# A change to a kernel

A Trainium2 kernel in raw Bass. Each change is traced through the code before it is run; then its result is given, and at the end why.

## The inputs

The reference program's inputs, by name, type and shape:

~~~text
L0_attn_x: float32 [8, 256, 128]
L0_attn_wq: float32 [1024, 128]
L0_attn_w_kv_down: float32 [64, 128]
L0_attn_w_k_up: float32 [1024, 64]
L0_attn_w_v_up: float32 [1024, 64]
L0_attn_wo: float32 [128, 1024]
L0_ffn_gate_w: float32 [128, 8]
L0_ffn_gate_b: float32 [8]
L0_ffn_w1: float32 [8, 128, 512]
L0_ffn_b1: float32 [8, 512]
L0_ffn_w2: float32 [8, 512, 128]
L0_ffn_b2: float32 [8, 128]
~~~

## The kernel

This version passes the check below. Parts that the changes do not touch are left out, as marked.

~~~python
from contextlib import ExitStack
import numpy as np
import concourse.bass as bass
from concourse import mybir
F32 = mybir.dt.float32
F32R = mybir.dt.float32r
BF16 = mybir.dt.bfloat16
I32 = mybir.dt.int32
U32 = mybir.dt.uint32
ALU = mybir.AluOpType
ACT = mybir.ActivationFunctionType
X_AXIS = mybir.AxisListType.X
P = 128
B, S, C = 8, 256, 128
NT = B * S // P
TPB = S // P
H, HD = 16, 64
HALF = HD // 2
LAT = 64
NG = 4
HPG = H // NG
NP = H // 2
NI = 2 * NG
E, FF = 8, 512
FB = FF // P
TOP_K = 2
NR = NT + E - 2
B1W = E * FF // P
BW = B1W + E * C // P
LN_EPS = 1e-5
NEG = -1e30
SW = P + S
def host_constants():
    f = np.float32
    inv = (f(1.0) / f(10000.0) ** (np.arange(0, HD, 2, dtype=f) / f(HD))).astype(f)
    ang = np.arange(S, dtype=f)[None, :] * np.tile(inv, HPG)[:, None]
# ... lines 37 to 49 left out
def wait(eng, s, v):
    if not isinstance(v, int) or v > 0:
        eng.wait_ge(s, v)
def build(nc, x, wqT, w_downT, w_kupT, w_vup, woT, gate_w, gate_b, w1, b1, w2, b2,
          c_rot, c_ident, c_mask, c_before, c_expert, c_excl, c_incl, c_tile, out):
    with ExitStack() as ctx:
        def sb(name, shape, dt=F32):
            return ctx.enter_context(nc.sbuf_tensor(name, shape, dt))
        def sem(name):
            return ctx.enter_context(nc.semaphore(name))
        bank = [ctx.enter_context(nc.psum_tensor(f"bank{i}", [P, 512], F32)) for i in range(8)]
        s_bank, t_bank, j_bank, o_bank, y_bank = bank[0:2], bank[2:4], bank[4:6], bank[6], bank[7]
        sorted_x = nc.dram_tensor("sorted_x", [NR * P, C], F32).ap()
        sorted_g = nc.dram_tensor("sorted_g", [NR * P, C], F32).ap()
# ... lines 64 to 78 left out
        ones16 = sb("ones16", [P, P], BF16)
        pos = sb("pos", [P, NT], U32)
        tile_e = sb("tile_e", [1, NR], I32)
        w1_sb = sb("w1_sb", [C, E * FF])
        w2_sb = sb("w2_sb", [P, FB, E, C])
# ... lines 84 to 100 left out
        def start_tensors():
            with ExitStack() as ph:
                t = {}
                for name, shape, dt in (
# ... lines 105 to 107 left out
                        ("gw", [C, E], F32), ("gw_h", [C, E], F32R), ("gw_l", [C, E], F32R), ("gb", [P, E], F32),
                        ("cex", [P, NT, E], F32), ("cexcl", [P, E, E], F32), ("cincl", [P, E, E], F32),
                        ("ctile", [1, NR, E], F32), ("cbef", [P, P], F32), ("cbef16", [P, P], BF16),
                        ("halfneg", [P, NT], F32), ("zeros", [P, C], F32),
                        ("st6", [P, NT, 6], F32), ("mv", [P, NT, 2], F32), ("veps", [P, NT], F32),
                        ("rstd", [P, NT], F32), ("lg", [P, NT, E], F32), ("top", [P, NT, E], F32),
                        ("topi", [P, NT, E], U32), ("topf", [P, NT, 2], F32), ("estar", [P, NT], F32),
                        ("hot", [P, NT, E], F32), ("hot16", [P, NT, E], BF16), ("cnt_i", [P, E], I32),
                        ("tiles_i", [P, E], I32), ("tiles_f", [P, E], F32), ("prod", [P, 2, E, E], F32),
                        ("excl", [P, E], F32), ("incl", [P, E], F32), ("base", [P, E], F32),
                        ("rank", [P, NT, E], F32), ("rank2", [P, NT, E], F32), ("posf", [P, NT], F32),
                        ("cmp", [1, NR, E], F32), ("tef", [1, NR], F32),
                        ("bias_in", [P, BW], F32), ("bias_rest", [P, 2, BW], F32), ("bias_parts", [P, 3, BW], BF16)):
                    t[name] = ph.enter_context(nc.sbuf_tensor(name, shape, dt))
                return t
        T = start_tensors()
        T["wq_in"] = w1_sb[:, 0:H * HD]
        T["wkup"] = w1_sb[:, H * HD:2 * H * HD]
        T["lgT"] = w1_sb[0:E, 2 * H * HD:2 * H * HD + NT * P]
        xsT = sb("xsT", [P, 2, P])
        hid = sb("hid", [P, 2, FF])
        hidT = sb("hidT", [P, 2, FB, P])
        xs = sb("xs", [P, 2, C])
        z = sb("z", [P, NR, C])
        NC_IN = 6
        x_in = [sem(f"x_in{q}") for q in range(4)]
# ... lines 134 to 145 left out
        dve_step = sem("dve_step")
# ... lines 147 to 159 left out
        latT_done = sem("latT_done")
        latT_high = sem("latT_high")
        latT_low = sem("latT_low")
        lat_turned = sem("lat_turned")
        lat_copied = sem("lat_copied")
        hot_ready = sem("hot_ready")
        cnt_done = sem("cnt_done")
        pos_ready = sem("pos_ready")
        tile_ready = sem("tile_ready")
        bias_step = sem("bias_step")
        bias_split = sem("bias_split")
        scattered = sem("scattered")
        proj_done = sem("proj_done")
        rope_done = sem("rope_done")
        staged_ready = sem("staged_ready")
        qk_in = [sem(f"qk_in{i}") for i in range(NG)]
        scores_done = sem("scores_done")
        masked_ready = sem("masked_ready")
        exp_done = sem("exp_done")
        rden_ready = sem("rden_ready")
        probs_ready = sem("probs_ready")
        probsT_done = sem("probsT_done")
        probsT_high = sem("probsT_high")
# ... lines 183 to 205 left out
        def program(eng, start, body, finish, experts):
# ... lines 207 to 214 left out
            finish(B - 1)
        def over_tiles(eng, step):
            step(-1, 1)
            step(0, 0)
# ... lines 219 to 224 left out
        def has(t, lead):
            return not isinstance(t, int) or 0 <= t + lead < NR
        def at(b, *which):
            return isinstance(b, int) and b in which
        def after(b, h):
            return (b, h + 1) if h + 1 < H else (b + 1, 0)
        def by_pool(b):
            return not at(b, 0, 1)
        block = ctx.enter_context(nc.Block())
        @block.sync
        def _(sp):
            def place(b, g):
# ... lines 237 to 239 left out
                for hh in range(HPG):
                    for half in range(2):
                        to = HD * (hh % 2) + HALF * half
                        sp.dma_start(qk_sb[to:to + HALF, :, 2 * g + hh // 2, :],
                                     staged[HALF * hh:HALF * (hh + 1), g % 2, half]).then_inc(qk_in[g], 16)
            def start():
                sp.sem_inc(out_done, 16)
                xv = x.rearrange("b (n p) c -> p (b n) c", p=P)
                def rows_in(q):
                    n = slice(q * NT // 4, (q + 1) * NT // 4)
                    sp.dma_start(x_sb[:, n, :], xv[:, n, :]).then_inc(x_in[q], 16)
                rows_in(0)
                sp.dma_start(T["wdnT"][:], w_downT).then_inc(wd_in, 16)
                sp.dma_start(T["gw"][:], gate_w).then_inc(wd_in, 16)
                sp.dma_start(ident[:], c_ident).then_inc(id_in, 16)
                sp.dma_start(T["wq_in"][:], wqT).then_inc(wq_in, 16)
                sp.dma_start(T["wkup"][:], w_kupT).then_inc(wk_in, 16)
                rows_in(1)
                sp.dma_start(rot[:], c_rot).then_inc(m_in, 16)
                sp.dma_start(T["wv_sb"][:], w_vup).then_inc(w_in, 16)
                sp.dma_start(T["wo_sb"][:], woT).then_inc(w_in, 16)
                for q in range(2, 4):
                    rows_in(q)
                for dst, src in (("cex", c_expert), ("cexcl", c_excl), ("cincl", c_incl),
                                 ("cbef", c_before), ("ctile", c_tile[0:1]),
                                 ("gb", gate_b.rearrange("(a e) -> a e", a=1).broadcast_to([P, E]))):
                    sp.dma_start(T[dst][:], src).then_inc(c_in, 16)
                sp.dma_start(mask[:, 0:P], c_mask).then_inc(m_in, 16)
                sp.dma_start(mask[:, 2 * P:3 * P], c_mask).then_inc(m_in, 16)
                sp.dma_start(T["bias_in"][:, 0:B1W], b1.rearrange("e (q f) -> (e q) f", f=B1W)).then_inc(fb_in, 16)
                sp.dma_start(T["bias_in"][:, B1W:BW], b2.rearrange("e (q f) -> (e q) f", f=BW - B1W)).then_inc(fb_in, 16)
                sp.wait_ge(zero_ready, 1)
                sp.dma_start(sorted_x.rearrange("(j p) c -> p j c", p=P),
                             T["zeros"][:].unsqueeze(1).broadcast_to([P, NR, C])).then_inc(zero_out, 16)
                for g in range(NG):
                    place(0, g)
                sp.wait_ge(wsplit_low, 4)
                sp.wait_ge(lg_done, 1)
                sp.dma_start(w1_sb[:].rearrange("p (e f) -> p e f", e=E), w1.rearrange("e c f -> c e f")).then_inc(f_in, 16)
                for k in range(FB):
                    sp.dma_start(w2_sb[:, k], w2.rearrange("e (k p) c -> k p e c", p=P)[k]).then_inc(f_in, 16)
                sp.wait_ge(bias_split, 1)
                for i in range(3):
                    sp.dma_start(b1_sb[i:i + 1, :].rearrange("a (p f) -> a p f", f=B1W),
                                 T["bias_parts"][:, i, 0:B1W]).then_inc(fb_spread, 16)
                    sp.dma_start(b2_sb[i:i + 1, :].rearrange("a (p f) -> a p f", p=P),
                                 T["bias_parts"][:, i, B1W:BW]).then_inc(fb_spread, 16)
            def store(b):
                ov = out.rearrange("b (n p) c -> b p n c", p=P)[bass.ds(b, 1)].rearrange("a p n c -> (a p) n c")
                sp.dma_start(ov, res[:]).then_inc(out_done, 16)
            def body(b, last):
                if not at(b, 0):
                    place(b, NG - 1)
                if not at(b, 0, 1):
                    sp.wait_ge(res_ready, b - 1)
                    sp.sem_inc(store_turn, 1)
                    store(b - 1)
                if not last:
                    for g in range(NG - 1):
                        place(b + 1, g)
                else:
                    sp.wait_ge(res_ready, B - 1)
                    store(0)
            def finish(b):
                if b == B - 1:
                    sp.wait_ge(res_ready, B)
                    store(b)
            def experts():
                sp.wait_ge(scattered, 16 * NT)
                def load(t, i):
                    wait(sp, xsT_done, t - 1)
                    sp.dma_start(xs[:, i, :], sorted_x[bass.ds(t * P, P), :]).then_inc(xs_in[i], 16)
                load(0, 0)
                load(1, 1)
                with sp.Fori(1, NR // 2) as m:
                    for i in range(2):
                        load(2 * m + i, i)
                for q in range(2):
                    n = slice(q * NR // 2, (q + 1) * NR // 2)
                    sp.wait_ge(g_ready, q + 1)
                    sp.dma_start(sorted_g.rearrange("(j p) c -> p j c", p=P)[:, n, :], z[:, n, :]).then_inc(g_out, 16)
# ... lines 321 to 323 left out
        def _(pool):
            def rotated(b, n):
                pool.wait_ge(rope_done, NI * b + n + 1)
                g = n // 2
                if g >= 2:
                    pool.wait_ge(qk_in[g - 2], 128 * b + 128)
                else:
                    wait(pool, qk_in[g + 2], 128 * b)
                pool.tensor_tensor(staged[:, g % 2, :, n % 2, :], rot_out[:, n % 2, :, 0:S], rot_out[:, n % 2, :, S:2 * S],
                                   op=ALU.add).then_inc(staged_ready, 1)
            def scale(b, h):
                pool.wait_ge(rden_ready, H * b + h + 1)
                wait(pool, probsT_done, H * b + h - 1)
                pool.sem_inc(scale_turn, 1)
                for i, c in enumerate(rows):
                    m = pool.tensor_scalar(probs[:, h % 2, c], pexp[:, h % 4, c], rden[:, h % 4, i:i + 1], 1.0,
                                           ALU.mult, ALU.mult)
                m.then_inc(probs_ready, 1)
            def split_biases():
                parts, rest = T["bias_parts"], T["bias_rest"]
                pool.wait_ge(fb_in, 32)
                pool.tensor_copy(parts[:, 0, :], T["bias_in"][:]).then_inc(bias_step, 1)
                pool.wait_ge(bias_step, 1)
                pool.tensor_tensor(rest[:, 0, :], T["bias_in"][:], parts[:, 0, :], op=ALU.subtract).then_inc(bias_step, 1)
                pool.wait_ge(bias_step, 2)
                pool.tensor_copy(parts[:, 1, :], rest[:, 0, :]).then_inc(bias_step, 1)
                pool.wait_ge(bias_step, 3)
                pool.tensor_tensor(rest[:, 1, :], rest[:, 0, :], parts[:, 1, :], op=ALU.subtract).then_inc(bias_step, 1)
                pool.wait_ge(bias_step, 4)
                pool.tensor_copy(parts[:, 2, :], rest[:, 1, :]).then_inc(bias_split, 1)
            def scatter(n):
                if n == 0:
                    pool.wait_ge(zero_out, 16)
                    pool.wait_ge(pos_ready, 1)
                pool.indirect_dma_start(
                    out=sorted_x, out_offset=bass.IndirectOffsetOnAxis(ap=pos[:, n:n + 1], axis=0),
                    in_=xn[:, n, :], in_offset=None).then_inc(scattered, 16)
            def gather(n):
                if n == 0:
                    pool.wait_ge(scattered, 16 * NT)
                    pool.wait_ge(g_out, 32)
                pool.indirect_dma_start(
                    out=gate[:, n, :], out_offset=None, in_=sorted_g,
                    in_offset=bass.IndirectOffsetOnAxis(ap=pos[:, n:n + 1], axis=0)).then_inc(g_in, 16)
            def start():
                pool.memset(T["zeros"][:], 0.0).then_inc(zero_ready, 1)
                pool.memset(mask[:, P:2 * P], 0.0)
                pool.memset(lat[:].bitcast(F32), 0.0)
                pool.memset(T["halfneg"][:], -0.5).then_inc(zero_ready, 1)
                pool.wait_ge(zero_ready, 2)
                def rstd(q):
                    n = slice(q * NT // 4, (q + 1) * NT // 4)
                    pool.wait_ge(var_ready, q + 1)
                    pool.tensor_tensor(T["rstd"][:, n], T["veps"][:, n], T["halfneg"][:, n],
                                       op=ALU.pow).then_inc(rstd_ready, 1)
                rstd(0)
                rstd(1)
                for n in range(NI):
                    if n in (2, 4):
                        rstd(n // 2 + 1)
                    rotated(0, n)
                split_biases()
            def body(b, last):
                for h in range(H):
                    if not (last and h == H - 1) and by_pool(after(b, h)[0]):
                        scale(*after(b, h))
                    if h == 1 and not at(b, 0):
                        rotated(b, NI - 1)
                    if h % 2 and h > 1 and not last:
                        rotated(b + 1, (h - 3) // 2)
                    if at(b, 0, 1) and h >= 4:
                        for n in ((2 * h - 8, 2 * h - 7) if h < 8 else (h,)):
                            (scatter, gather)[b](n)
            program(pool, start, body, lambda b: None, lambda: None)
        @block.vector
        def _(dve):
            step = [0]
            def then(ins):
                step[0] += 1
                ins.then_inc(dve_step, 1)
                dve.wait_ge(dve_step, step[0])
            def rotate(b, n, r):
                if r == 0:
                    dve.wait_ge(proj_done, NI * b + n + 1)
                    wait(dve, staged_ready, NI * b + n - 1)
                m = dve.tensor_tensor(rot_out[:, n % 2, r, :], j_bank[n % 2][:], rot[:, r, :], op=ALU.mult)
                if r == 1:
                    m.then_inc(rope_done, 1)
            def row_max(b, h):
                for i, c in enumerate(rows):
                    t = dve.tensor_tensor_reduce(masked[:, h % 2, c], s_bank[h % 2][:, c], mask[:, c], -1.0, -NEG * 1e8,
                                                 ALU.add, ALU.min, negmax[:, h % 2, i:i + 1])
                t.then_inc(masked_ready, 1)
            def denominators(b, h, ahead=True):
                dve.wait_ge(exp_done, H * b + h + 1)
                if ahead:
                    dve.wait_ge(scores_done, H * b + h + 3)
                dve.reciprocal(rden[:, h % 4, :], rowsum[:, h % 4, :]).then_inc(rden_ready, 1)
            def probs_low(b, h):
                dve.wait_ge(probsT_high, H * b + h + 1)
                dve.tensor_tensor(probsT[:, h % 2, 1, :], t_bank[h % 2][:, 0:SW], probsT[:, h % 2, 0, :].bitcast(F32),
                                  op=ALU.subtract).then_inc(probsT_ready, 1)
            def stats(q):
                dve.wait_ge(x_in[q], 16)
                n4 = range(q * NT // 4, (q + 1) * NT // 4)
                for n in n4:
                    last = dve.bn_stats(T["st6"][:, n, :], x_sb[:, n, :])
                then(last)
                for n in n4:
                    last = dve.bn_aggr(T["mv"][:, n, :], T["st6"][:, n, :])
                then(last)
                n = slice(q * NT // 4, (q + 1) * NT // 4)
                dve.tensor_scalar(T["veps"][:, n], T["mv"][:, n, 1], LN_EPS, None, ALU.add).then_inc(var_ready, 1)
            def normalise(q):
                dve.wait_ge(rstd_ready, q + 1)
                for n in range(q * NT // 4, (q + 1) * NT // 4):
                    dve.tensor_scalar(xn[:, n, :], x_sb[:, n, :], T["mv"][:, n, 0:1], T["rstd"][:, n:n + 1],
                                      ALU.subtract, ALU.mult).then_inc(xn_ready, 1)
            def turned_low(q):
                dve.wait_ge(xT_high, q + 1)
                c = slice(q * 512, (q + 1) * 512)
                dve.tensor_tensor(xnT_l[:, c], bank[q][:], xnT_h[:, c].bitcast(F32), op=ALU.subtract).then_inc(xT_low, 1)
            def route_top():
                hot, top, topi = T["hot"], T["top"], T["topi"]
                dve.wait_ge(lg_done, 1)
                then(dve.tensor_tensor(T["lg"][:], y_bank[:, 0:NT * E].rearrange("p (n e) -> p n e", e=E),
                                       T["gb"][:].unsqueeze(1).broadcast_to([P, NT, E]), op=ALU.add))
                for n in range(NT):
                    last = dve.max(top[:, n, :], T["lg"][:, n, :])
                then(last)
            def route_index():
                hot, top, topi = T["hot"], T["top"], T["topi"]
                for n in range(NT):
                    last = dve.max_index(topi[:, n, :], top[:, n, :], T["lg"][:, n, :])
                then(last)
                then(dve.tensor_copy(T["topf"][:], topi[:, :, 0:2]))
                then(dve.tensor_reduce(T["estar"][:], T["topf"][:], X_AXIS, ALU.max))
                then(dve.tensor_tensor(hot[:], T["cex"][:], T["estar"][:].unsqueeze(2).broadcast_to([P, NT, E]),
                                       op=ALU.is_equal))
                dve.tensor_copy(T["hot16"][:], hot[:]).then_inc(hot_ready, 1)
            def route_place():
                dve.wait_ge(cnt_done, 1)
                then(dve.tensor_scalar(T["cnt_i"][:], y_bank[:, 256:256 + E], float(P - 1), None, ALU.add))
                then(dve.tensor_scalar(T["tiles_i"][:], T["cnt_i"][:], 7, None, ALU.arith_shift_right))
                then(dve.tensor_copy(T["tiles_f"][:], T["tiles_i"][:]))
                tb = T["tiles_f"][:].unsqueeze(1).broadcast_to([P, E, E])
                prod, base, rank = T["prod"], T["base"], T["rank"]
                dve.tensor_tensor(prod[:, 0], T["cexcl"][:], tb, op=ALU.mult)
                then(dve.tensor_tensor(prod[:, 1], T["cincl"][:], tb, op=ALU.mult))
                dve.tensor_reduce(T["excl"][:], prod[:, 0], X_AXIS, ALU.add)
                then(dve.tensor_reduce(T["incl"][:], prod[:, 1], X_AXIS, ALU.add))
                then(dve.tensor_scalar(base[:], T["excl"][:], float(P), None, ALU.mult))
                then(dve.tensor_tensor(rank[:], y_bank[:, 0:NT * E].rearrange("p (n e) -> p n e", e=E),
                                       base[:].unsqueeze(1).broadcast_to([P, NT, E]), op=ALU.add))
                then(dve.tensor_tensor(T["rank2"][:], rank[:], T["hot"][:], op=ALU.mult))
                then(dve.tensor_reduce(T["posf"][:], T["rank2"][:], X_AXIS, ALU.add))
                dve.tensor_copy(pos[:], T["posf"][:]).then_inc(pos_ready, 1)
                then(dve.tensor_tensor(T["cmp"][:], T["incl"][0:1, :].unsqueeze(1).broadcast_to([1, NR, E]),
                                       T["ctile"][:], op=ALU.is_le))
                then(dve.tensor_reduce(T["tef"][:], T["cmp"][:], X_AXIS, ALU.add))
                dve.tensor_scalar(tile_e[:], T["tef"][:], float(E - 1), None, ALU.min).then_inc(tile_ready, 1)
            def start():
                def weight_low(n, lo, hi, whole, k):
                    dve.wait_ge(wsplit_high, n + 1)
                    dve.scalar_tensor_tensor(out=lo, in0=whole, scalar=k, in1=hi.bitcast(F32), op0=ALU.mult,
                                             op1=ALU.subtract).then_inc(wsplit_low, 1)
                def latents_low(q):
                    dve.wait_ge(latT_high, q + 1)
                    c = slice(q * 512, (q + 1) * 512)
                    dve.tensor_tensor(latT[LAT:P, c], bank[6][LAT:P, :], latT[LAT:P, c].bitcast(F32),
                                      op=ALU.subtract).then_inc(latT_low, 1)
                dve.memset(ones16[:], 1.0).then_inc(hot_ready, 1)
                stats(0)
                normalise(0)
                weight_low(0, T["wdnT_l"][:], T["wdnT_h"][:], T["wdnT"][:], 1.0)
                weight_low(1, T["gw_l"][:], T["gw_h"][:], T["gw"][:], 1.0)
                turned_low(0)
                weight_low(2, wq_l[:], wq_h[:], T["wq_in"][:], HD ** -0.5)
                weight_low(3, wk_l[:], wk_h[:], T["wkup"][:], 1.0)
                latents_low(0)
                stats(1)
                dve.wait_ge(m_in, 48)
                for n in range(NI):
                    rotate(0, n, 0)
                    rotate(0, n, 1)
                    q = n // 2
                    if n in (0, 2, 4):
                        normalise(q + 1)
                    if n in (1, 3):
                        stats(q + 2)
                    if n in (2, 4, 6):
                        turned_low(q)
                    if n == 7:
                        dve.wait_ge(zero_ready, 2)
                        for h in range(2):
                            dve.wait_ge(scores_done, h + 1)
                            row_max(0, h)
                    if n in (3, 5, 7):
                        latents_low(q)
                dve.wait_ge(scores_done, 3)
                dve.wait_ge(exp_done, 1)
                row_max(0, 2)
                dve.wait_ge(c_in, 16 * NC_IN)
                dve.tensor_copy(T["cbef16"][:], T["cbef"][:]).then_inc(hot_ready, 1)
                denominators(0, 0, ahead=False)
            def latents(b):
                if at(b, 0):
                    dve.wait_ge(lat_copied, 1)
                wait(dve, pv_done, H * b)
                dve.tensor_copy(lat[:, :, :, LAT:2 * LAT], lat_all[:, bass.ds(2 * b, 2), :, :].bitcast(F32)
                                .rearrange("p n s l -> p s n l")).then_inc(lat_ready, 1)
            def gate_product(b):
                dve.wait_ge(y_done, b + 1)
                dve.wait_ge(g_in, 16 * NT)
                dve.wait_ge(out_done, 16 * b)
                dve.tensor_tensor(gated[:].rearrange("p n c -> p (n c)"), y_bank[:, 0:2 * C],
                                  gate[:, bass.ds(2 * b, 2), :].rearrange("p n c -> p (n c)"),
                                  op=ALU.mult).then_inc(y_read, 1)
            def residual(b):
                dve.wait_ge(y_read, b + 1)
                dve.tensor_tensor(res[:], gated[:], x_sb[:, bass.ds(2 * b, 2), :], op=ALU.add).then_inc(res_ready, 1)
            def body(b, last):
                for h in range(H):
                    if not (last and h == H - 1):
                        denominators(*after(b, h), ahead=(h + 3 < H or not last))
                    if h + 3 < H:
                        row_max(b, h + 3)
                    elif not last:
                        row_max(b + 1, h + 3 - H)
                    probs_low(b, h)
                    if h == 0:
                        latents(b)
                        if not at(b, 0, 1):
                            rotate(b, NI - 1, 1)
                    elif not last:
                        if h % 2:
                            rotate(b + 1, h // 2, 0)
                        else:
                            rotate(b + 1, h // 2 - 1, 1)
                    if h == 2 and not at(b, 0, 1):
                        gate_product(b - 1)
                    if h == 3 and not at(b, 0, 1):
                        residual(b - 1)
                    if at(b, 0) and h in (0, 1, 3):
                        (route_top, route_index, None, route_place)[h]()
                    if last and h == 8:
                        dve.wait_ge(out_done, 16 * (B - 1))
                        then(dve.tensor_tensor(y_keep[:], y_keep[:], gate[:, 0:2, :], op=ALU.mult))
                        dve.tensor_tensor(res[:], y_keep[:], x_sb[:, 0:2, :], op=ALU.add).then_inc(res_ready, 1)
            def finish(b):
                if b == 0:
                    rotate(1, NI - 1, 1)
                    dve.wait_ge(y_done, 1)
                    dve.tensor_copy(y_keep[:].rearrange("p n c -> p (n c)"), y_bank[:, 0:2 * C]).then_inc(y_read, 1)
                else:
                    dve.wait_ge(out_done, 16 * B)
                    gate_product(b)
                    residual(b)
            def experts():
                def step(t, i):
                    o = 1 - i
                    if has(t, 2):
                        dve.wait_ge(xsT_done, t + 3)
                        wait(dve, h_done, t + 1)
                        dve.tensor_copy(xsT[:, i, :], bank[i][:, 0:P]).then_inc(xsT_ready, 1)
                    if has(t, 0):
                        dve.wait_ge(hidT_done, t + 1)
                        wait(dve, e_done, t - 1)
                        dve.tensor_copy(hidT[:, i].rearrange("p k n -> p (k n)"), t_bank[i][:]).then_inc(hidT_ready, 1)
                    if has(t, -1):
                        dve.wait_ge(e_done, t)
                        dve.tensor_scalar(z[:, bass.ds(t - 1, 1), :].rearrange("p a c -> p (a c)"), bank[6 + o][:, 0:C],
                                          float(TOP_K), None, ALU.mult).then_inc(z_ready, 1)
                dve.wait_ge(xsT_done, 1)
                dve.tensor_copy(xsT[:, 0, :], bank[0][:, 0:P]).then_inc(xsT_ready, 1)
                over_tiles(dve, step)
            program(dve, start, body, finish, experts)
        @block.scalar
        def _(act):
            def exponentials(b, h):
                act.wait_ge(masked_ready, H * b + h + 1)
                wait(act, probs_ready, H * b + h - 3)
                for i, c in enumerate(rows):
                    e = act.activation(pexp[:, h % 4, c], masked[:, h % 2, c], ACT.Exp, bias=negmax[:, h % 2, i:i + 1],
                                       scale=-1.0, accum_out=rowsum[:, h % 4, i:i + 1])
                e.then_inc(exp_done, 1)
            def scale(b, h):
                act.wait_ge(rden_ready, H * b + h + 1)
                wait(act, probsT_done, H * b + h - 1)
                for i, c in enumerate(rows):
                    m = act.mul(probs[:, h % 2, c], pexp[:, h % 4, c], rden[:, h % 4, i:i + 1])
                m.then_inc(probs_ready, 1)
            def probs_high(b, h):
                act.wait_ge(probsT_done, H * b + h + 1)
                wait(act, pv_done, H * b + h - 1)
                act.copy(probsT[:, h % 2, 0, :], t_bank[h % 2][:, 0:SW]).then_inc(probsT_high, 1)
            def ctx_out(b, p):
                act.wait_ge(pv_done, H * b + 2 * p + 2)
                if p == 0:
                    wait(act, y_done, b)
                act.copy(ctxT[:, p, :], o_bank[:, 0:S]).then_inc(ctx_ready, 1)
            def start():
                act.wait_ge(wd_in, 32)
                act.copy(T["wdnT_h"][:], T["wdnT"][:]).then_inc(wsplit_high, 1)
                act.copy(T["gw_h"][:], T["gw"][:]).then_inc(wsplit_high, 1)
                def latents_copied(q):
                    act.wait_ge(lat_turned, q + 1)
                    act.copy(lat_all[:, q * NT // 4:(q + 1) * NT // 4].rearrange("p n s l -> p (n s l)"),
                             bank[7][:]).then_inc(lat_copied, 1)
                for q in range(4):
                    c = slice(q * 512, (q + 1) * 512)
                    act.wait_ge(xT_done, q + 1)
                    act.copy(xnT_h[:, c], bank[q][:]).then_inc(xT_high, 1)
                    if q == 3:
                        exponentials(0, 0)
                    if q == 0:
                        act.wait_ge(wq_in, 16)
                        act.mul(wq_h[:], T["wq_in"][:], HD ** -0.5).then_inc(wsplit_high, 1)
                    if q == 1:
                        act.wait_ge(vo_done, 1)
                        for i in range(2):
                            act.copy(vo_sb[:, 4 * i:4 * i + 4, :].rearrange("p n c -> p (n c)"), bank[2 + i][:]).then_inc(vo_ready, 1)
                    act.wait_ge(latT_done, q + 1)
                    act.copy(latT[:, c], bank[6][:]).then_inc(latT_high, 1)
                    if q == 0:
                        act.wait_ge(wk_in, 16)
                        act.copy(wk_h[:], T["wkup"][:]).then_inc(wsplit_high, 1)
                    act.wait_ge(lgT_done, q + 1)
                    act.copy(T["lgT"][:, c], bank[q][0:E, :]).then_inc(lgT_ready, 1)
                    if q > 0:
                        latents_copied(q - 1)
                latents_copied(3)
                exponentials(0, 1)
                scale(0, 0)
            def body(b, last):
                for h in range(H):
                    if h + 2 < H:
                        exponentials(b, h + 2)
                    elif not last:
                        exponentials(b + 1, h + 2 - H)
                    if not by_pool(after(b, h)[0]):
                        scale(*after(b, h))
                    probs_high(b, h)
                    if h == 0 and not at(b, 0, 1):
                        ctx_out(b - 1, NP - 1)
                    if h % 2 == 0 and h > 0:
                        ctx_out(b, h // 2 - 1)
            def finish(b):
                ctx_out(b, NP - 1)
            def experts():
                def step(t, i):
                    if has(t, 1):
                        act.wait_ge(h_done, t + 2)
                        wait(act, hidT_done, t)
                        act.activation(hid[:, 1 - i, :], j_bank[1 - i][:], ACT.Gelu).then_inc(hid_ready, 1)
                over_tiles(act, step)
                for q in range(2):
                    n = slice(q * NR // 2, (q + 1) * NR // 2)
                    act.wait_ge(z_ready, (q + 1) * NR // 2)
                    act.activation(z[:, n, :], z[:, n, :], ACT.Silu).then_inc(g_ready, 1)
            program(act, start, body, finish, experts)
        @block.tensor
        def _(pe):
            def split_matmul(o, lhs, rhs, start=True, stop=True):
                (lh, ll), (rh, rl) = lhs, rhs
                pe.matmul(o, lh, rh, start=start, stop=False)
                pe.matmul(o, lh, rl, start=False, stop=False)
                return pe.matmul(o, ll, rh, start=False, stop=stop)
            def project(b, n):
                g = n // 2
                wait(pe, rope_done, NI * b + n - 1)
                for half in range(2):
                    c = slice((2 * g + half) * P, (2 * g + half + 1) * P)
                    o, t = j_bank[n % 2][:, half * S:(half + 1) * S], bass.ds(b * S, S)
                    if n % 2 == 0:
                        m = split_matmul(o, (wq_h[:, c], wq_l[:, c]), (xnT_h[:, t], xnT_l[:, t]))
                    else:
                        pe.matmul(o, wk_h[:, c], latT[:, t], start=True, stop=False)
                        m = pe.matmul(o, wk_l[:, c], latT[:, t], start=False, stop=True)
                m.then_inc(proj_done, 1)
            def scores(b, h):
# ... lines 705 to 711 left out
            def turn(b, h):
                pe.wait_ge(probs_ready, H * b + h + 1)
                wait(pe, probsT_ready, H * b + h - 1)
                for k in range(3):
                    t = pe.transpose(t_bank[h % 2][:, k * P:(k + 1) * P], probs[:, h % 2, k * P:(k + 1) * P], ident[:])
                t.then_inc(probsT_done, 1)
            def values(b, h):
# ... lines 719 to 724 left out
                split_matmul(o_bank[:, 0:S], [lat[:, k, 0, c] for k in range(2)],
                             [probsT[:, h % 2, k, 0:S] for k in range(2)], start=(h % 2 == 0), stop=False)
                split_matmul(o_bank[:, P:S], [lat[:, k, 1, c] for k in range(2)],
                             [probsT[:, h % 2, k, S:SW] for k in range(2)], start=False,
                             stop=(h % 2 == 1)).then_inc(pv_done, 1)
            def output(b, p):
                if p == 0:
                    wait(pe, y_read, b)
                pe.wait_ge(ctx_ready, NP * b + p + 1)
                for i in range(2):
                    m = pe.matmul(y_bank[:, i * C:(i + 1) * C], ctxT[:, p, i * P:(i + 1) * P], vo_sb[:, p, :],
                                  start=(p == 0 and i == 0), stop=(p == NP - 1), skip_group_check=True)
                if p == NP - 1:
                    m.then_inc(y_done, 1)
            def turn_rows(q):
                for n in range(q * NT // 4, (q + 1) * NT // 4):
                    pe.wait_ge(xn_ready, n + 1)
                    t = pe.transpose(bank[q][:, (n % 4) * P:(n % 4 + 1) * P], xn[:, n, :], ident[:])
                t.then_inc(xT_done, 1)
            def count_tokens():
                hot16 = T["hot16"]
                pe.wait_ge(hot_ready, 3)
                pe.matmul(y_bank[:, 0:NT * E], T["cbef16"][:], hot16[:].rearrange("p n e -> p (n e)"),
                          start=True, stop=False, skip_group_check=True)
                for n in range(NT - 1):
                    pe.matmul(y_bank[:, (n + 1) * E:NT * E].rearrange("p (n e) -> p n e", e=E), ones16[:],
                              hot16[:, n:n + 1, :].broadcast_to([P, NT - 1 - n, E]),
                              start=False, stop=(n == NT - 2), skip_group_check=True)
                for n in range(NT):
                    m = pe.matmul(y_bank[:, 256:256 + E], ones16[:], hot16[:, n, :], start=False, stop=(n == NT - 1),
                                  skip_group_check=True)
                m.then_inc(cnt_done, 1)
            def start():
                def latents_of(q):
                    c = slice(q * 512, (q + 1) * 512)
                    if q == 0:
                        pe.wait_ge(wsplit_low, 2)
                    pe.wait_ge(xT_low, q + 1)
                    wait(pe, latT_low, q)
                    split_matmul(bank[6][:], (T["wdnT_h"][:], T["wdnT_l"][:]), (xnT_h[:, c], xnT_l[:, c])).then_inc(latT_done, 1)
                    split_matmul(bank[q][0:E, :], (T["gw_h"][:], T["gw_l"][:]), (xnT_h[:, c], xnT_l[:, c])).then_inc(lgT_done, 1)
                def turn_latents(q):
                    pe.wait_ge(latT_low, q + 1)
                    wait(pe, lat_copied, q)
                    for n in range(4):
                        k = (4 * q + n) * P
                        m = pe.transpose(bank[7][:, n * P:(n + 1) * P], latT[:, k:k + P].bitcast(F32), ident[:])
                    m.then_inc(lat_turned, 1)
# ... lines 773 to 803 left out
                for n in range(NT):
                    m = pe.transpose(y_bank[:, n * E:(n + 1) * E], T["lgT"][:, n * P:(n + 1) * P], ident[0:E, 0:E])
                m.then_inc(lg_done, 1)
            def body(b, last):
                for h in range(H):
                    if h + 3 < H:
                        scores(b, h + 3)
                    elif not last:
                        scores(b + 1, h + 3 - H)
                    turn(b, h)
                    if h > 0:
                        values(b, h - 1)
                    elif not at(b, 0, 1):
                        values(b - 1, H - 1)
                    if at(b, 0) and h == 2:
                        count_tokens()
                    if at(b, 0) and h == 7:
                        pe.wait_ge(pos_ready, 1)
                        for p in range(3):
                            output(b, p)
                    elif h == 1 and not at(b, 0, 1):
                        output(b - 1, NP - 1)
                    elif h % 2 and h >= (9 if at(b, 0) else 3):
                        output(b, h // 2 - 1)
                    if h % 2 == 0 and not last:
                        project(b + 1, h // 2)
            def finish(b):
                values(b, H - 1)
                output(b, NP - 1)
            def experts():
                pe.wait_ge(fb_spread, 96)
                pe.wait_ge(f_in, 16 * (1 + FB))
                pe.wait_ge(tile_ready, 1)
                pe.wait_ge(masked_ready, H + 3)
                pe.wait_ge(rope_done, 2 * NI)
                pe.wait_ge(y_read, 1)
                def experts_of(first, count):
                    return nc.values_load_multi_w_load_instructions(
                        tile_e[0:1, bass.ds(first, count)], engines=[mybir.EngineType.PE], min_val=0, max_val=E - 1)[1]
                ids = [None] * 4
                def turn_tile(t, i):
                    pe.wait_ge(xs_in[i], (t - i) * 8 + 16)
                    wait(pe, xsT_ready, t - 1)
                    pe.transpose(bank[i][:, 0:P], xs[:, i, :], ident[:]).then_inc(xsT_done, 1)
                def step(t, i):
                    o = 1 - i
                    if i == 0 or at(t, -1):
                        lo, hi = (0, 4) if not isinstance(t, int) else (max(0, i + 1 - t), min(4, i + NR - t))
                        ids[lo:hi] = experts_of(t - i + lo - 1, hi - lo)
                    if has(t, 1):
                        e = ids[2 + i]
                        pe.wait_ge(xsT_ready, t + 2)
                        wait(pe, hid_ready, t)
                        pe.matmul(j_bank[o][:], ones16[0:3, :], b1_sb[:, bass.ds(e * FF, FF)], start=True, stop=False)
                        pe.matmul(j_bank[o][:], xsT[:, o, :], w1_sb[:, bass.ds(e * FF, FF)],
                                  start=False, stop=True).then_inc(h_done, 1)
                    if has(t, 2):
                        turn_tile(t + 2, i)
                    if has(t, 0):
                        pe.wait_ge(hid_ready, t + 1)
                        wait(pe, hidT_ready, t - 1)
                        for k in range(FB):
                            m = pe.transpose(t_bank[i][:, k * P:(k + 1) * P], hid[:, i, k * P:(k + 1) * P], ident[:])
                        m.then_inc(hidT_done, 1)
                    if has(t, -1):
                        e = ids[i]
                        pe.wait_ge(hidT_ready, t)
                        wait(pe, z_ready, t - 2)
                        pe.matmul(bank[6 + o][:, 0:C], ones16[0:3, :], b2_sb[:, bass.ds(e * C, C)], start=True, stop=False)
                        for k in range(FB):
                            m = pe.matmul(bank[6 + o][:, 0:C], hidT[:, o, k, :],
                                          w2_sb[:, k, :, :].rearrange("p e c -> p (e c)")[:, bass.ds(e * C, C)],
                                          start=False, stop=(k == FB - 1))
                        m.then_inc(e_done, 1)
                turn_tile(0, 0)
                over_tiles(pe, step)
                pe.wait_ge(z_ready, NR)
            program(pe, start, body, finish, experts)
def kernel(**inputs):
# ... lines 883 to 886 left out
    arrays = {
        "x": g["L0_attn_x"],
        "wqT": by_half(g["L0_attn_wq"]),
        "w_downT": np.tile(g["L0_attn_w_kv_down"].T, (1, 2)),
        "w_kupT": np.tile(by_half(g["L0_attn_w_k_up"]), (2, 1)),
# ... lines 892 to 903 left out
    aps = {k: nc.dram_tensor(f"in_{k}", v.shape, mybir.dt.from_np(v.dtype), kind="ExternalInput").ap()
           for k, v in arrays.items()}
    out = nc.dram_tensor("out", (B, S, C), F32, kind="ExternalOutput").ap()
# ... lines 907 to 910 left out
~~~

## The check

Each version is built for the chip and then run in the instruction-level simulator with its race detector on. The run must end, and the outputs must be finite and agree with the reference within bounds. A version can fail by a data race, a semaphore race, a deadlock, NaN or inf, wrong values, a read of memory that it has not written, or a refusal by the build. The simulator fills memory that was never written with NaN and refuses most reads of bytes that still belong to an earlier tile.

## Change 1, to the kernel above

~~~diff
--- before.py
+++ after.py
@@ -114,8 +114,8 @@
                         ("topi", [P, NT, E], U32), ("topf", [P, NT, 2], F32), ("estar", [P, NT], F32),
                         ("hot", [P, NT, E], F32), ("hot16", [P, NT, E], BF16), ("cnt_i", [P, E], I32),
                         ("tiles_i", [P, E], I32), ("tiles_f", [P, E], F32), ("prod", [P, 2, E, E], F32),
-                        ("excl", [P, E], F32), ("incl", [P, E], F32), ("base", [P, E], F32),
-                        ("rank", [P, NT, E], F32), ("rank2", [P, NT, E], F32), ("posf", [P, NT], F32),
+                        ("base", [P, E], F32),
+                        ("rank", [P, NT, E], F32), ("counts", [P, NT * E], F32),
                         ("cmp", [1, NR, E], F32), ("tef", [1, NR], F32),
                         ("bias_in", [P, BW], F32), ("bias_rest", [P, 2, BW], F32), ("bias_parts", [P, 3, BW], BF16)):
                     t[name] = ph.enter_context(nc.sbuf_tensor(name, shape, dt))
@@ -166,7 +166,9 @@
         cnt_done = sem("cnt_done")
         pos_ready = sem("pos_ready")
         tile_ready = sem("tile_ready")
-        bias_step = sem("bias_step")
+        pool_step = sem("pool_step")
+        cnt_read = sem("cnt_read")
+        tiles_ready = sem("tiles_ready")
         bias_split = sem("bias_split")
         scattered = sem("scattered")
         proj_done = sem("proj_done")
@@ -339,18 +341,40 @@
                     m = pool.tensor_scalar(probs[:, h % 2, c], pexp[:, h % 4, c], rden[:, h % 4, i:i + 1], 1.0,
                                            ALU.mult, ALU.mult)
                 m.then_inc(probs_ready, 1)
+            step = [0]
+            def then(ins):
+                step[0] += 1
+                ins.then_inc(pool_step, 1)
+                pool.wait_ge(pool_step, step[0])
             def split_biases():
                 parts, rest = T["bias_parts"], T["bias_rest"]
                 pool.wait_ge(fb_in, 32)
-                pool.tensor_copy(parts[:, 0, :], T["bias_in"][:]).then_inc(bias_step, 1)
-                pool.wait_ge(bias_step, 1)
-                pool.tensor_tensor(rest[:, 0, :], T["bias_in"][:], parts[:, 0, :], op=ALU.subtract).then_inc(bias_step, 1)
-                pool.wait_ge(bias_step, 2)
-                pool.tensor_copy(parts[:, 1, :], rest[:, 0, :]).then_inc(bias_step, 1)
-                pool.wait_ge(bias_step, 3)
-                pool.tensor_tensor(rest[:, 1, :], rest[:, 0, :], parts[:, 1, :], op=ALU.subtract).then_inc(bias_step, 1)
-                pool.wait_ge(bias_step, 4)
+                then(pool.tensor_copy(parts[:, 0, :], T["bias_in"][:]))
+                then(pool.tensor_tensor(rest[:, 0, :], T["bias_in"][:], parts[:, 0, :], op=ALU.subtract))
+                then(pool.tensor_copy(parts[:, 1, :], rest[:, 0, :]))
+                then(pool.tensor_tensor(rest[:, 1, :], rest[:, 0, :], parts[:, 1, :], op=ALU.subtract))
                 pool.tensor_copy(parts[:, 2, :], rest[:, 1, :]).then_inc(bias_split, 1)
+            def add_up(v, width):
+                half = width // 2
+                while half >= 1:
+                    o = v[..., 0:half]
+                    ins = pool.tensor_tensor(o, v[..., 0:half], v[..., half:2 * half], op=ALU.add)
+                    then(ins)
+                    half //= 2
+            def route_place():
+                counts, prod, base, rank = T["counts"], T["prod"], T["base"], T["rank"]
+                pool.wait_ge(cnt_read, 1)
+                pool.wait_ge(tiles_ready, 1)
+                tb = T["tiles_f"][:].unsqueeze(1).broadcast_to([P, E, E])
+                pool.tensor_tensor(prod[:, 0], T["cexcl"][:], tb, op=ALU.mult)
+                then(pool.tensor_tensor(prod[:, 1], T["cincl"][:], tb, op=ALU.mult))
+                add_up(prod[:], E)
+                then(pool.tensor_scalar(base[:], prod[:, 0, :, 0], float(P), None, ALU.mult))
+                then(pool.tensor_tensor(rank[:], counts[:, 0:NT * E].rearrange("p (n e) -> p n e", e=E),
+                                        base[:].unsqueeze(1).broadcast_to([P, NT, E]), op=ALU.add))
+                then(pool.tensor_tensor(rank[:], rank[:], T["hot"][:], op=ALU.mult))
+                add_up(rank[:], E)
+                pool.tensor_copy(pos[:], rank[:, :, 0]).then_inc(pos_ready, 1)
             def scatter(n):
                 if n == 0:
                     pool.wait_ge(zero_out, 16)
@@ -385,6 +409,8 @@
                 split_biases()
             def body(b, last):
                 for h in range(H):
+                    if at(b, 0) and h == 4:
+                        route_place()
                     if not (last and h == H - 1) and by_pool(after(b, h)[0]):
                         scale(*after(b, h))
                     if h == 1 and not at(b, 0):
@@ -444,7 +470,7 @@
                 c = slice(q * 512, (q + 1) * 512)
                 dve.tensor_tensor(xnT_l[:, c], bank[q][:], xnT_h[:, c].bitcast(F32), op=ALU.subtract).then_inc(xT_low, 1)
             def route_top():
-                hot, top, topi = T["hot"], T["top"], T["topi"]
+                top = T["top"]
                 dve.wait_ge(lg_done, 1)
                 then(dve.tensor_tensor(T["lg"][:], y_bank[:, 0:NT * E].rearrange("p (n e) -> p n e", e=E),
                                        T["gb"][:].unsqueeze(1).broadcast_to([P, NT, E]), op=ALU.add))
@@ -452,33 +478,23 @@
                     last = dve.max(top[:, n, :], T["lg"][:, n, :])
                 then(last)
             def route_index():
-                hot, top, topi = T["hot"], T["top"], T["topi"]
+                top, topi = T["top"], T["topi"]
                 for n in range(NT):
                     last = dve.max_index(topi[:, n, :], top[:, n, :], T["lg"][:, n, :])
                 then(last)
                 then(dve.tensor_copy(T["topf"][:], topi[:, :, 0:2]))
                 then(dve.tensor_reduce(T["estar"][:], T["topf"][:], X_AXIS, ALU.max))
-                then(dve.tensor_tensor(hot[:], T["cex"][:], T["estar"][:].unsqueeze(2).broadcast_to([P, NT, E]),
+                then(dve.tensor_tensor(T["hot"][:], T["cex"][:], T["estar"][:].unsqueeze(2).broadcast_to([P, NT, E]),
                                        op=ALU.is_equal))
-                dve.tensor_copy(T["hot16"][:], hot[:]).then_inc(hot_ready, 1)
-            def route_place():
+                dve.tensor_copy(T["hot16"][:], T["hot"][:]).then_inc(hot_ready, 1)
+            def count_tiles():
                 dve.wait_ge(cnt_done, 1)
                 then(dve.tensor_scalar(T["cnt_i"][:], y_bank[:, 256:256 + E], float(P - 1), None, ALU.add))
                 then(dve.tensor_scalar(T["tiles_i"][:], T["cnt_i"][:], 7, None, ALU.arith_shift_right))
-                then(dve.tensor_copy(T["tiles_f"][:], T["tiles_i"][:]))
-                tb = T["tiles_f"][:].unsqueeze(1).broadcast_to([P, E, E])
-                prod, base, rank = T["prod"], T["base"], T["rank"]
-                dve.tensor_tensor(prod[:, 0], T["cexcl"][:], tb, op=ALU.mult)
-                then(dve.tensor_tensor(prod[:, 1], T["cincl"][:], tb, op=ALU.mult))
-                dve.tensor_reduce(T["excl"][:], prod[:, 0], X_AXIS, ALU.add)
-                then(dve.tensor_reduce(T["incl"][:], prod[:, 1], X_AXIS, ALU.add))
-                then(dve.tensor_scalar(base[:], T["excl"][:], float(P), None, ALU.mult))
-                then(dve.tensor_tensor(rank[:], y_bank[:, 0:NT * E].rearrange("p (n e) -> p n e", e=E),
-                                       base[:].unsqueeze(1).broadcast_to([P, NT, E]), op=ALU.add))
-                then(dve.tensor_tensor(T["rank2"][:], rank[:], T["hot"][:], op=ALU.mult))
-                then(dve.tensor_reduce(T["posf"][:], T["rank2"][:], X_AXIS, ALU.add))
-                dve.tensor_copy(pos[:], T["posf"][:]).then_inc(pos_ready, 1)
-                then(dve.tensor_tensor(T["cmp"][:], T["incl"][0:1, :].unsqueeze(1).broadcast_to([1, NR, E]),
+                dve.tensor_copy(T["tiles_f"][:], T["tiles_i"][:]).then_inc(tiles_ready, 1)
+            def tile_experts():
+                dve.wait_ge(pos_ready, 1)
+                then(dve.tensor_tensor(T["cmp"][:], T["prod"][0:1, 1, :, 0].unsqueeze(1).broadcast_to([1, NR, E]),
                                        T["ctile"][:], op=ALU.is_le))
                 then(dve.tensor_reduce(T["tef"][:], T["cmp"][:], X_AXIS, ALU.add))
                 dve.tensor_scalar(tile_e[:], T["tef"][:], float(E - 1), None, ALU.min).then_inc(tile_ready, 1)
@@ -542,6 +558,7 @@
             def residual(b):
                 dve.wait_ge(y_read, b + 1)
                 dve.tensor_tensor(res[:], gated[:], x_sb[:, bass.ds(2 * b, 2), :], op=ALU.add).then_inc(res_ready, 1)
+            routing = {0: route_top, 1: route_index, 3: count_tiles, 8: tile_experts}
             def body(b, last):
                 for h in range(H):
                     if not (last and h == H - 1):
@@ -564,8 +581,8 @@
                         gate_product(b - 1)
                     if h == 3 and not at(b, 0, 1):
                         residual(b - 1)
-                    if at(b, 0) and h in (0, 1, 3):
-                        (route_top, route_index, None, route_place)[h]()
+                    if at(b, 0) and h in routing:
+                        routing[h]()
                     if last and h == 8:
                         dve.wait_ge(out_done, 16 * (B - 1))
                         then(dve.tensor_tensor(y_keep[:], y_keep[:], gate[:, 0:2, :], op=ALU.mult))
@@ -617,6 +634,9 @@
                 act.wait_ge(probsT_done, H * b + h + 1)
                 wait(act, pv_done, H * b + h - 1)
                 act.copy(probsT[:, h % 2, 0, :], t_bank[h % 2][:, 0:SW]).then_inc(probsT_high, 1)
+            def read_counts():
+                act.wait_ge(cnt_done, 1)
+                act.copy(T["counts"][:], y_bank[:, 0:NT * E]).then_inc(cnt_read, 1)
             def ctx_out(b, p):
                 act.wait_ge(pv_done, H * b + 2 * p + 2)
                 if p == 0:
@@ -661,13 +681,15 @@
                         exponentials(b, h + 2)
                     elif not last:
                         exponentials(b + 1, h + 2 - H)
+                    probs_high(b, h)
                     if not by_pool(after(b, h)[0]):
                         scale(*after(b, h))
-                    probs_high(b, h)
                     if h == 0 and not at(b, 0, 1):
                         ctx_out(b - 1, NP - 1)
                     if h % 2 == 0 and h > 0:
                         ctx_out(b, h // 2 - 1)
+                    if at(b, 0) and h == 3:
+                        read_counts()
             def finish(b):
                 ctx_out(b, NP - 1)
             def experts():
@@ -818,7 +840,8 @@
                     if at(b, 0) and h == 2:
                         count_tokens()
                     if at(b, 0) and h == 7:
-                        pe.wait_ge(pos_ready, 1)
+                        pe.wait_ge(cnt_read, 1)
+                        pe.wait_ge(tiles_ready, 1)
                         for p in range(3):
                             output(b, p)
                     elif h == 1 and not at(b, 0, 1):
~~~

### Trace

1. Inventory in diff order.
   - Tensors: `excl`, `incl`, `rank2`, `posf` go and `counts` [P, 128] F32 arrives.
   - Semaphores: `bias_step` becomes `pool_step`; `cnt_read` and `tiles_ready` are new.
   - Pool: gets `then`, a rewritten `split_biases`, `add_up`, and `route_place`, called at b=0, h=4.
   - DVE: `route_top` and `route_index` change names only. `count_tiles` runs at h=3 and `tile_experts` at h=8.
   - ACT: `read_counts` runs at the end of h=3, and `probs_high` moves before `scale`.
   - PE: at h=7 the wait on `pos_ready` becomes waits on `cnt_read` and `tiles_ready`.

2. Space. Per partition, 32+32+512+64 = 640 bytes go and 512 come, so the group shrinks by 128 bytes. No name that was removed is still read: `incl` is replaced by `T["prod"][0:1, 1, :, 0]`, and `excl` by `prod[:, 0, :, 0]`.

3. Pool step counts. `split_biases` makes steps 1 to 4. In `route_place` the two products end in step 5. `add_up(prod[:], 8)` runs half=4, 2, 1 as steps 6, 7, 8. Base is 9, the rank add 10, the multiply by `hot` 11, and `add_up(rank[:], 8)` takes 12, 13, 14. The final copy increments `pos_ready`. Only Pool increments `pool_step`, and every increment is waited for before the next, so no other increment can meet a wait.

4. Does the first product, `prod[:, 0]`, have cover with no increment of its own? The next instruction carries step 5. The Trainium skill's GPSIMD page says that a core takes instruction N+1 after finishing its share of N, and that completion needs all eight cores. Step 5 therefore implies that every core finished both products.

5. Arithmetic of `add_up`. With half=4, element j becomes v[j]+v[j+4] for j=0..3. Then half=2 and half=1 leave the full sum at index 0. The output coincides exactly with the first input, and the second input is disjoint from it. The products lie along the last axis because `tb` is broadcast over axis 1, so `prod[:, 0, :, 0]` is the old `excl` and `prod[:, 1, :, 0]` the old `incl`. For rank, (counts+base)*hot summed over E at index 0 equals the old `posf`. These are small whole numbers, exact in fp32, and the copy to U32 `pos` has the same meaning as before.

6. Operands. Every Pool operand in `route_place` is SBUF: `counts`, `prod`, `base`, `rank`, `hot`, `tiles_f`, `cexcl`, `cincl`, `pos`. None is PSUM, which Pool cannot reach. The view of `prod[..., 0:half]` has free dimensions 2, 8, half, all within one partition.

7. Writers before first reads on Pool.
   - `counts`: `act.copy(T["counts"][:], y_bank[:, 0:NT * E]).then_inc(cnt_read, 1)`, then `pool.wait_ge(cnt_read, 1)`.
   - `tiles_f`: covered by `tiles_ready`.
   - `cexcl` and `cincl`: DVE passed `dve.wait_ge(c_in, 16 * NC_IN)` in `start`, ahead of the `tiles_ready` increment.
   - `hot`: its DVE write is followed by a `then` wait at h=1.

   All four are closed.

8. Could Pool stall the pipeline at h=4? Its last step before that is `rotated(1, 0)` at h=3, which needs `rope_done` 9, from DVE's `rotate(1, 0, 1)` at h=2. `route_place` needs ACT h=3 and DVE h=3, both of which need `cnt_done` from PE h=2. PE there needs `hot_ready` 3, incremented by DVE at h=1. DVE at h=5 does `rotate(1, 2, 0)` and waits for `staged_ready` 9, already given by Pool at h=3. At h=7 it waits for 10, from Pool h=5, after `route_place`. DVE h=8 waits for `pos_ready`, which needs nothing past h=3. No cycle is found.

9. The swap on ACT. `probs_high(b, h)` needs `turn(b, h)`, whose `probs_ready` H*b+h+1 comes from `scale(b, h)`, issued one trip earlier, or at b=0, h=0 in `start`. It also needs `pv_done` H*b+h-1, from `values(h-2)` in PE trip h-1. Neither depends on `scale(h+1)`. `scale(h+1)` needs `denominators(h+1)`, which stands before `probs_low(h)` on DVE. At b=1, h=15, the scale of (2, 0) belongs to Pool, as before. The swap adds no cycle.

10. PE at h=7. `output(0, 0)` overwrites `y_bank`. Its readers are now ACT (columns 0..127) and DVE (256..263). `cnt_read` follows the first; `tiles_ready` follows the second through the `then` waits. Write after read is closed.

11. `tile_experts` reads `prod` after `dve.wait_ge(pos_ready, 1)`, and Pool waited for the step of each prod write before that increment. Later buffers such as `xs` may share the bytes of the closed `T` group. Can SP load `xs` before DVE h=8? SP runs `place(1, 2)` in body 0, and the wait inside `place` is left out. On the printed side, the DMA reads `staged` data that Pool makes from n=4 and 5, and n=5 follows `rotate(1, 5, 1)` at DVE h=12. No new gap is visible.

12. Are the two readers of `y_bank` ordered with each other? ACT: `act.wait_ge(cnt_done, 1)`, then it reads bank 7, columns 0..127, partitions 0..127. DVE: `dve.wait_ge(cnt_done, 1)`, then `dve.tensor_scalar(T["cnt_i"][:], y_bank[:, 256:256 + E], ...)` reads the same bank and partitions. The old code had both reads on DVE. The PSUM page of the Trainium skill says that two engines on one bank and quadrant at once collide, reads against reads included, even at disjoint columns.

13. Indirect ordering for step 12. Before its read ACT did `scale(0, 4)`, which waits for `rden_ready` 5, incremented by DVE at the start of its h=3. DVE's count read comes after that, behind `row_max(0, 6)`, `probs_low(0, 3)` and `rotate(1, 1, 0)`. The last increments that DVE takes from ACT before its read are `probsT_high` 4 and `exp_done`, both earlier than `read_counts`. After its read ACT waits for `masked_ready` 7, too late to matter. So neither read is ordered before the other in either direction; they can overlap whenever ACT's three-part stretch and DVE's stretch end together.

14. Does an earlier pair already do this? `probs_high` and `probs_low` on `t_bank` are separated by `probsT_high`, `turned_low` by `xT_high`, and `latents_low` by `latT_high`. The new pair has no such separator.

15. Weighing. Values, step counts, lifetimes and progress all close. What stays open is the unordered ACT and DVE access to bank 7. It writes nothing, so it counts only if the check treats two reads of one bank as a conflict, or if the two overlap in time. The forecast is a PSUM bank conflict, with considerable room for a pass because both accesses are reads.

Verdict before the run: it fails with a data race (chance of passing: 52 in 100).

### Result

The version failed with a data race.

~~~text
PsumBankConflict: PSUM bank conflict (core 0): DVE READ(bank7) and the earlier Activation READ(bank7) both use PSUM bank 7, partitions 0-31, and nothing orders them: the earlier instruction is Activation instruction #50 and engine DVE is only synchronized with Activation instructions through #47.
Prior Instruction I-1853 : ACT TensorCopy wait:S[cnt_done]>=1 out=[dt.float32@counts_set:[[128, 128], [1, 128]]] in=[dt.float32@bank7_set:[[512, 128], [1, 128]]]  update:S[cnt_read]++1
Current Instruction I-1048 : DVE TensorScalarPtr wait:S[cnt_done]>=1 out=[dt.int32@cnt_i_set:[[8, 128], [1, 8]]] in=[dt.float32@bank7_set+256:[[512, 128], [1, 8]], 127] op0=AluOpType.add reverse0=False op1=AluOpType.bypass reverse1=False apply_transpose=False is_tensor_scalar_addr=False is_scalar_tensor_tensor=False is_tensor_tensor_scan=False negate_second_output=False  update:S[dve_step]++1
~~~

## Trying a fix

Steps 12 and 13 found it: Activation instruction #50 is the `counts` copy and the DVE read is the `cnt_i` add, both on bank 7, with DVE synchronized only through Activation #47. The repair can order one read after the other; `cnt_read` already marks the copy's end.

~~~diff
--- before.py
+++ after.py
@@ -489,5 +489,5 @@
                 dve.tensor_copy(T["hot16"][:], T["hot"][:]).then_inc(hot_ready, 1)
             def count_tiles():
-                dve.wait_ge(cnt_done, 1)
+                dve.wait_ge(cnt_read, 1)
                 then(dve.tensor_scalar(T["cnt_i"][:], y_bank[:, 256:256 + E], float(P - 1), None, ALU.add))
                 then(dve.tensor_scalar(T["tiles_i"][:], T["cnt_i"][:], 7, None, ALU.arith_shift_right))
~~~

`cnt_read` rises when the copy completes, and ACT took `cnt_done` first, so DVE still follows the matmuls. Before this wait DVE has passed `probsT_high` 4 and given `rden_ready` 5, leaving ACT only `scale(0, 4)` and the copy, neither needing later DVE work. No cycle appears. No count or space changes; the remaining risk is a fault in Pool's new `route_place` that the conflict hid. Chance of passing: 89 in 100.

The patched version failed with a semaphore race.

~~~text
SemaphoreRace: Pool (I-559) increments semaphore 155:probs_ready from 32 to 33 and is not ordered after PE (I-3818)'s wait for it >= 32, which can be met by Activation (I-2212) (incremented it to 32) and also by this update: on hardware the wait may pass after either.
~~~

### A second try, on top of the first

The first fault is gone; another that it hid now shows. ACT's `scale(1, 15)` raises `probs_ready` to 32, which PE's `turn(1, 15)` awaits, and Pool's `scale(2, 0)` raises it to 33. Pool waits for `rden_ready` 33 and `probsT_done` 31. Before the change `scale(1, 15)` preceded `probs_high(1, 14)`, so `probsT_high` 31, taken in DVE's `probs_low(1, 14)` before `rden_ready` 33, implied it. The swap on ACT cut that. `exp_done` 33 and `scores_done` 35 also come ahead of `scale(1, 15)` and `turn(1, 15)`. Pool could thus stand in for the missing ACT increment. The repair must order Pool's first scale after count 32. A wait at this handover does so and keeps the swap; every later scale is Pool's own.

~~~diff
--- before.py
+++ after.py
@@ -337,4 +337,6 @@
                 pool.wait_ge(rden_ready, H * b + h + 1)
                 wait(pool, probsT_done, H * b + h - 1)
+                if at(b, 2) and h == 0:
+                    pool.wait_ge(probs_ready, H * b)
                 pool.sem_inc(scale_turn, 1)
                 for i, c in enumerate(rows):
~~~

Pool's increment to 33 now follows all 32 that PE's wait counts, so it cannot replace one. ACT's `scale(1, 15)` needs `rden_ready` 32 and `probsT_done` 30, neither of which depends on Pool's `scale(2, 0)`, and the old order already imposed this dependency through DVE, so no cycle appears. No semaphore count or buffer changes. What remains is another order that the swap removed, or one in the left-out lines. Chance of passing: 87 in 100.

The patched version passed the check.

The run confirms both orders together. The first hunk alone failed, the second was not run alone, and the patched version was not run on a chip. The patch cures both faults and keeps the swap, giving up the overlap of DVE's count read with ACT's copy. The second wait restores an order that the old code had through DVE. The first forecast's "the remaining risk is a fault in Pool's new `route_place`" is false: the hidden fault lay in the swap.

## Why change 1 failed

Two rules decide the case. The Trainium skill's PSUM page asks for an order between two engines on one bank and quadrant, even for reads of disjoint columns. In the passing kernel DVE made both reads itself. On a chip, if the reads overlap, the page measures status 1004 and mostly wrong data for a ScalarE read beside a VectorE read. Whether they overlap in this kernel is not known.

The second rule concerns a wait for at least a count. An increment that the wait did not count is safe when it is ordered after the wait, or after the increments that the wait counted. ACT's old order, scale before `probs_high`, supplied the latter through DVE. Without it PE could turn `probs[:, 1]` before ACT had finished scaling it, with no error raised.

The trace in hindsight. Steps 12 and 13 decided the first fault and hold. The result settles step 15's doubt: read against read counts, with no overlap in time shown. Step 13's "three-part stretch" rests on `rows`, whose definition is left out; the missing order does not depend on it.

Step 9 tested the swap only for a cycle, and step 15 left one thing open where there were two. The second run showed the other: the swap also removed the order between the last ACT increment of `probs_ready` and Pool's first.

To carry over. When a change moves an access of PSUM to another engine, check that semaphores order it against every other engine's access to the same bank and quadrant, reads against reads and disjoint columns included. When it swaps two instructions on an engine, list which later increments the earlier one used to stand before, above all where a semaphore passes from one incrementing engine to another.
